# A change to a kernel

A Trainium2 kernel in Tile. Each change is traced through the code before it is run; then its result is given, and at the end why.

## The inputs

From the reference program:

~~~python
kernel_name = 'mk_hybrid_d2_jaxref_r8_e64ec9'
~~~

The reference program's inputs, by name, type and shape:

~~~text
L0_attn_a_hidden_states: float32 [4, 1024, 128]
L0_attn_a_Wq: float32 [128, 128]
L0_attn_a_Wf: float32 [128, 128]
L0_attn_a_Wi: float32 [128, 128]
L0_attn_a_Wo: float32 [128, 128]
L0_attn_b_Wq: float32 [128, 128]
L0_attn_b_Wk: float32 [128, 128]
L0_attn_b_Wv: float32 [128, 1024]
L0_attn_b_Wo: float32 [1024, 128]
L0_ffn_gate_weight: float32 [8, 128]
L0_ffn_ln_gamma: float32 [128]
L0_ffn_ln_beta: float32 [128]
L0_ffn_wi: float32 [8, 128, 512]
L0_ffn_wo: float32 [8, 512, 128]
L0_ffn_conf_w1: float32 [64, 128]
L0_ffn_conf_b1: float32 [64]
L0_ffn_conf_w2: float32 [1, 64]
L0_ffn_conf_b2: float32 [1]
L0_ffn_comp_w: float32 [1, 128]
L0_ffn_comp_b: float32 [1]
L1_attn_a_Wq: float32 [128, 128]
L1_attn_a_bq: float32 [128]
L1_attn_a_Wk: float32 [128, 128]
L1_attn_a_bk: float32 [128]
L1_attn_a_Wv: float32 [128, 128]
L1_attn_a_bv: float32 [128]
L1_attn_a_Wo: float32 [128, 128]
L1_attn_a_bo: float32 [128]
L1_attn_b_W_attn: float32 [128, 384]
L1_attn_b_b_attn: float32 [384]
L1_attn_b_W_proj: float32 [128, 128]
L1_attn_b_b_proj: float32 [128]
L1_attn_b_temperature: float32 [1]
L1_ffn_w1_w: float32 [512, 128]
L1_ffn_w1_s: float32 [512]
L1_ffn_w2_w: float32 [512, 128]
L1_ffn_w2_s: float32 [512]
L1_ffn_h1_w: float32 [512, 512]
L1_ffn_h1_s: float32 [512]
L1_ffn_h2_w: float32 [512, 512]
L1_ffn_h2_s: float32 [512]
L1_ffn_w3_w: float32 [128, 512]
L1_ffn_w3_s: float32 [128]
~~~

## The kernel

This version passes the check below. Parts that the changes do not touch are left out, as marked.

~~~python
import math
from collections import deque
from contextlib import ExitStack, contextmanager
from functools import partial
import numpy as np
import concourse.bass as bass
import concourse.tile as tile
from concourse import mybir
from concourse._compat import with_exitstack
from concourse.masks import make_identity
F32 = mybir.dt.float32
I32 = mybir.dt.int32
# ... lines 13 to 16 left out
P = 128
B, T = 4, 1024
NB = T // P
NT = B * NB
H = 16
DK = P // H
NE, CAP, NI = 8, 256, 512
NSLOT = NE * CAP
NH = 512
NEAR = 2 * NB + 4
EPS = 1e-5
BIG = 1e30
class Core:
    def __init__(self, ctx: ExitStack, tc: tile.TileContext):
        self.tc, self.nc = tc, tc.nc
        nc = tc.nc
        self.const = ctx.enter_context(tc.tile_pool(name="const", bufs=1))
        self.x = self.const.tile([P, NT, P], F32, name="x")
        self.ident = self.const.tile([P, P], F32, name="ident")
        make_identity(nc, self.ident)
        self.ones = self.const.tile([P, P], F32, name="ones")
        nc.gpsimd.memset(self.ones, 1.0)
        self.turn = 0
    @contextmanager
    def psum(self, name, singles, doubles):
        space = bass.MemoryType.PSUM
        with (
            self.tc.tile_pool(name=f"{name}_ps1", bufs=singles, space=space) as self.ps1,
            self.tc.tile_pool(name=f"{name}_ps2", bufs=doubles, space=space) as self.ps2,
        ):
            yield
# ... lines 48 to 57 left out
    def transpose(self, dst, srcs, scale=None):
        for i in range(0, len(srcs), 4):
            part = srcs[i : i + 4]
            ps = self.bank()
            for j, src in enumerate(part):
                self.nc.tensor.transpose(ps[:, j * P : (j + 1) * P], src, self.ident)
            n = len(part) * P
            if scale is None:
                self.evacuate(dst[:, i * P : i * P + n], ps[:, :n])
            else:
                self.nc.scalar.activation(dst[:, i * P : i * P + n], ps[:, :n], AF.Copy, scale=scale)
    def layernorm(self, pool, dst, src, n, scalar=False):
# ... lines 70 to 85 left out
        if scalar:
            nc.vector.scalar_tensor_tensor(c, mv[:, :, 0], -1.0, r, ALU.mult, ALU.mult)
            for t in range(n):
                nc.scalar.activation(
                    dst[:, t, :], src[:, t, :], AF.Identity, bias=c[:, t : t + 1], scale=r[:, t : t + 1]
# ... lines 91 to 96 left out
    def normed(self, pool, b, bufs=2):
        xn = pool.tile([P, NB, P], F32, tag="xn", name="xn", bufs=bufs)
        self.layernorm(pool, xn, self.x[:, b * NB : (b + 1) * NB, :], NB)
        xnT = pool.tile([P, T], F32, tag="xnT", name="xnT")
        self.transpose(xnT, [xn[:, t, :] for t in range(NB)])
        return xnT
    def load(self, pool, name, ap, engine=None):
        t = pool.tile(list(ap.shape), F32, tag=name, name=name)
        (engine or self.nc.sync).dma_start(t, ap)
        return t
    def add_to_x(self, t, ps):
        self.nc.vector.tensor_add(self.x[:, t, :], self.x[:, t, :], ps)
def gated_linear_attention(k: Core, wqf_d, wi_d, wo_rep_d, x_d, prepare, after):
    nc, tc = k.nc, k.tc
    scale = DK ** (-0.5)
    with tc.tile_pool(name="gla_w", bufs=1) as wp, tc.tile_pool(name="gla", bufs=2) as pool:
        for b in range(B):
# ... lines 114 to 117 left out
            if b == 0:
                wqf = k.load(wp, "gla_wqf", wqf_d, nc.scalar)
                wi = k.load(wp, "gla_wi", wi_d, nc.scalar)
                wo_rep = k.load(wp, "gla_wo", wo_rep_d, nc.scalar)
        wi_rep = wp.tile([P, DK, P], F32, name="wi_rep")
        cols = wi.rearrange("p (h j) -> p h j", j=DK)
        for j in range(DK):
            nc.gpsimd.tensor_copy(
                wi_rep[:, j, :].rearrange("p (h c) -> p h c", c=DK),
                cols[:, :, j : j + 1].to_broadcast([P, H, DK]),
            )
        prepare()
        ready = {}
        def front(b):
# ... lines 132 to 134 left out
            xnT = pool.tile([P, T], F32, tag="xnT", name="xnT")
# ... lines 136 to 138 left out
            for t in range(0, NB, 2):
# ... lines 140 to 159 left out
                for g in range(4):
                    nc.scalar.activation(e[:, g, :], e[:, g, :], AF.Copy, scale=ssum[:, g : g + 1])
                yield
            qT = pool.tile([P, T], F32, tag="qT", name="qT")
            k.transpose(qT, [sm[:, t, 0, :] for t in range(NB)], scale)
            aT = pool.tile([P, T], F32, tag="aT", name="aT")
            k.transpose(aT, [sm[:, t, 1, :] for t in range(NB)], 1.0)
            kT = pool.tile([P, T], F32, tag="kT", name="kT")
            nc.scalar.activation(kT, aT, AF.Copy, bias=1.0, scale=-1.0)
            ready[b] = xnT, qT, aT, kT
            yield
        def values(b, j):
            v = k.banks()
            for c in range(2):
                nc.tensor.matmul(
                    v[:, c * 512 : (c + 1) * 512],
                    lhsT=wi_rep[:, j, :],
                    rhs=ready[b][0][:, c * 512 : (c + 1) * 512],
# ... lines 178 to 181 left out
        columns = [(b, j) for b in range(B) for j in range(DK)]
        following = iter(())
        for _ in front(0):
# ... lines 185 to 187 left out
        for n in range(len(columns) + 2):
            if n < len(columns):
                b, j = columns[n]
                _, qT, aT, kT = ready[b]
                v = coming
                u = pool.tile([P, T], F32, tag="u", name="u")
# ... lines 194 to 201 left out
                if j == DK - 1:
# ... lines 203 to 205 left out
                s = pool.tile([P, T], F32, tag="s", name="s", bufs=4)
# ... lines 207 to 209 left out
                for _ in range(3):
                    next(following, None)
            if n >= 2:
# ... lines 213 to 216 left out
                for t in range(NB):
                    cut = slice(t * P, (t + 1) * P)
                    nc.tensor.matmul(
                        out[b][:, cut], lhsT=s[:, cut], rhs=wo_rep[:, j, :], start=(j == 0 and t % 4 == 0),
                        stop=(j == DK - 1), skip_group_check=True,
                    )
                if j == DK - 1:
                    rows = k.x[:, b * NB : (b + 1) * NB, :].rearrange("p t d -> p (t d)")
                    nc.vector.tensor_add(rows, rows, out.pop(b))
                    for _ in following:
                        pass
                    following = after(pool, b)
        for _ in following:
            pass
class Experts:
    def __init__(self, k: Core, pool, dram, gateT_d, gamma_d, beta_d, wi_d, wo_d):
        nc = k.nc
        self.gateT = k.load(pool, "gateT", gateT_d)
        self.gamma = k.load(pool, "gamma", gamma_d)
        self.beta = k.load(pool, "beta", beta_d)
        self.wi_d, self.wo_d = wi_d, wo_d
        self.less = pool.tile([P, NE], F32, name="less")
        nc.gpsimd.iota(
            self.less, [[1, NE]], base=-NE, channel_multiplier=0, allow_small_or_imprecise_dtypes=True
        )
        self.spare = pool.tile([P, NT], F32, name="spare")
        nc.gpsimd.iota(
            self.spare, [[P, NT]], base=NSLOT, channel_multiplier=1, allow_small_or_imprecise_dtypes=True
        )
        self.before = pool.tile([P, P], F32, name="before")
        nc.gpsimd.affine_select(
            out=self.before, in_=k.ones, pattern=[[1, P]], compare_op=ALU.is_ge, fill=0.0,
            base=-1, channel_multiplier=-1,
        )
        self.carry = pool.tile([P, NE, NB], F32, name="carry")
        nc.gpsimd.memset(self.carry, 1.0)
        nc.gpsimd.memset(self.carry[:, :, 0:1], 0.0)
        self.taken = pool.tile([P, NE], F32, name="taken")
        self.weight = pool.tile([P, NT], F32, name="weight")
        self.slot = pool.tile([P, NT], I32, name="slot")
        self.slots = dram.tile([NSLOT + NT * P, P], F32, name="slots")
        self.sent = []
        self.answers = [dram.tile([NSLOT, P], F32, name=f"answers{i}") for i in range(2)]
        zero = pool.tile([P, P], F32, name="zero")
        nc.gpsimd.memset(zero, 0.0)
        for i in range(NSLOT // P):
            nc.scalar.dma_start(self.slots[i * P : (i + 1) * P, :], zero)
    def load(self, k: Core, pool):
        return [
            (
                k.load(pool, f"wi{e}", self.wi_d[e]),
                k.load(pool, f"wo{e}", self.wo_d[e].rearrange("(c p) h -> p c h", p=P)),
            )
            for e in range(NE)
        ]
def dispatch(k: Core, m: Experts, pool, name, b, tags):
# ... lines 273 to 278 left out
    if b == 0:
        nc.vector.memset(m.taken, 0.0)
        m.sent.clear()
# ... lines 282 to 308 left out
    for to, i in ((z, 1), (x, 0)):
        for t in range(NB):
            nc.scalar.activation(
                to[:, t, :], x[:, t, :], AF.Identity, bias=shift[:, i, t : t + 1], scale=r[:, i, t : t + 1]
            )
        yield
    zT = pool.tile([P, T], F32, tag=tags[1], name="zT", bufs=1)
    for i in range(0, NB, 4):
        ps = k.bank()
        for j in range(4):
            nc.tensor.transpose(ps[:, j * P : (j + 1) * P], z[:, i + j, :], k.ident)
        nc.scalar.activation(zT[:, i * P : (i + 4) * P], ps, AF.Identity, bias=m.beta, scale=m.gamma)
# ... lines 321 to 331 left out
    top_b = top.unsqueeze(2).to_broadcast(shape)
    less_b = m.less.unsqueeze(1).to_broadcast(shape)
# ... lines 334 to 338 left out
    nc.vector.tensor_tensor(onehot, less_b, who.unsqueeze(2).to_broadcast(shape), ALU.is_equal)
# ... lines 340 to 343 left out
    ps = k.bank()
# ... lines 345 to 369 left out
    base = tile_of("base")
    nc.vector.tensor_scalar(base, who, float(NE), float(CAP), ALU.add, ALU.mult)
    spare = m.spare[:, cut]
    to = tile_of("to")
    nc.vector.tensor_add(to, base, rank)
    nc.vector.tensor_sub(to, to, spare)
    nc.vector.tensor_mul(to, to, keep)
    nc.vector.tensor_add(to, to, spare)
    to_i = pool.tile([P, NB], I32, tag="d_to_i", name="d_to_i", bufs=2)
    nc.vector.tensor_copy(to_i, to)
    nc.vector.tensor_mul(rank, rank, keep)
    nc.vector.tensor_add(base, base, rank)
    nc.vector.tensor_copy(m.slot[:, cut], base)
    yield
    for t in range(NB):
# ... lines 385 to 390 left out
        k.tc.declare_no_dep(sent.ins, group=f"sent_{name}", reason="rows of their own")
# ... lines 392 to 395 left out
def experts(k: Core, m: Experts, which, weights, pool):
    nc, x = k.nc, k.x
    answers = m.answers[which]
    for e, (wi, wo) in enumerate(weights):
        rows = slice(e * CAP, (e + 1) * CAP)
        given = pool.tile([P, CAP // P, P], F32, tag="given", name="given", bufs=NE)
        load = nc.sync.dma_start(given, m.slots[rows, :].rearrange("(a p) f -> p a f", p=P))
# ... lines 403 to 407 left out
        ps = k.bank()
        for a in range(CAP // P):
            nc.tensor.transpose(ps[:, a * P : (a + 1) * P], given[:, a, :], k.ident)
# ... lines 411 to 424 left out
        for a in range(CAP // P):
            for c in range(NI // P):
                nc.tensor.matmul(
                    ops[:, a * P : (a + 1) * P],
                    lhsT=hid[:, c, a * P : (a + 1) * P],
                    rhs=wo[:, c, :],
# ... lines 431 to 435 left out
        nc.scalar.dma_start(answers[rows, :].rearrange("(a p) f -> p a f", p=P), answer)
# ... lines 437 to 440 left out
            out_offset=None,
            in_=answers,
            in_offset=bass.IndirectOffsetOnAxis(ap=m.slot[:, t : t + 1], axis=0),
        )
        nc.vector.scalar_tensor_tensor(
            x[:, t, :], got, m.weight[:, t : t + 1], x[:, t, :], ALU.mult, ALU.add
        )
class Pairs:
    def __init__(self, k: Core, pool, dram, name, held, near):
# ... lines 450 to 499 stand in the diff
        q = self.q[n % self.held][rows, queries]
        kk = self.k_[n % self.held][rows, keys]
        lhsT, rhs = (q, kk) if stationary == "q" else (kk, q)
        self.k.nc.tensor.matmul(out, lhsT=lhsT, rhs=rhs, start=True, stop=stop, skip_group_check=True)
    def hide(self, ps, g):
        for a in range(2):
            part = self.halves[64 * g : 64 * g + 64, a]
            self.k.nc.tensor.matmul(
                ps, lhsT=part[:, 0, :], rhs=part[:, 1, :], start=False, stop=(a == 1),
                skip_group_check=True,
            )
    def maxima(self, n, pool, steps):
        k, nc = self.k, self.k.nc
        nm = pool.tile([P, 2, 2, NB], F32, tag="nm", name="nm", bufs=3)
        for i, c in steps:
            cols = min(512, (i + 1) * P - 512 * c)
            for g in range(2):
# ... lines 517 to 521 left out
                to = nm[:, c, g, i : i + 1]
                if i < 4 * (c + 1):
                    junk = pool.tile([P, 512], F32, tag="junk", name="junk", bufs=1)
                    nc.vector.tensor_tensor_reduce(
                        junk[:, :cols], ps[:, :cols], self.mask[:, 512 - cols :], -1.0, 3e38,
                        ALU.add, ALU.min, to,
                    )
                else:
                    nc.vector.tensor_reduce(to, ps[:, :cols], AX.X, ALU.max, negate=True)
            yield
        nc.vector.tensor_tensor(nm[:, 0, :, 4:], nm[:, 0, :, 4:], nm[:, 1, :, 4:], ALU.min)
        def finish():
            ps = k.bank()
            nc.tensor.transpose(ps[:16, :P], nm[:, 0].rearrange("p g i -> p (g i)"), k.ident)
# ... lines 536 to 539 left out
            for g in range(2):
                for r, part in enumerate((hi, lo)):
                    at = 64 * g + self.rows + r
                    nc.sync.dma_start(
                        self.q[n % self.held].bitcast(F32)[at : at + 1, :].rearrange("o (i c) -> o i c", c=P),
                        part.bitcast(F32)[g * NB : (g + 1) * NB, :],
# ... lines 546 to 549 left out
def softmax_attention(k: Core, pairs: Pairs, work, ps_e, scale, maxima, prologue, consume, hold, beside):
    nc = k.nc
    per = H // 2
    count = B * per
    def all_maxima():
        finish = None
        for n in range(count):
            pieces = maxima(n)
            next(pieces)
# ... lines 559 to 561 left out
            finish = yield from pieces
# ... lines 563 to 565 left out
    def some(n=1):
        for _ in range(min(n, len(later))):
# ... lines 568 to 570 left out
    for n in range(4):
        pairs.load(n)
    for _ in range(len(BY_QUERY) * 3):
        next(ahead, None)
    late = None
    for first in range(0, count, 2):
        if first % per == 2 and first // per + 1 < B:
            prologue(first // per + 1)
        for n in (first + 4, first + 5):
            if n < count:
                pairs.load(n)
        for c, j in BY_KEY:
# ... lines 583 to 585 left out
            for i in range(2):
                n = first + i
                ps = ps_e.tile([P, 2, 512], F32, tag="scores", name="scores")
                for g in range(2):
                    pairs.product(
# ... lines 591 to 593 left out
                if j >= 4 * c:
                    for g in range(2):
                        pairs.hide(ps[:, g, :P], g)
                tag = "e_first" if hold and j == 0 else "e"
                e = work.tile([P, 2, 512], F32, tag=tag, name=tag)
                nc.scalar.activation(e[:, :, :w], ps[:, :, :w], AF.Exp, scale=scale)
# ... lines 600 to 608 left out
    for part in late:
        later.extend(part() or ())
# ... lines 611 to 614 left out
def causal_attention(k: Core, pairs: Pairs, wq_d, wk_d, wv_d, wo_d, after):
# ... lines 616 to 618 left out
    with (
        tc.tile_pool(name="ca", bufs=1) as one,
        tc.tile_pool(name="ca_s", bufs=2) as two,
        tc.tile_pool(name="ca_e", bufs=4) as work,
        tc.tile_pool(name="ca_ps", bufs=4, space=space) as k.ps1,
        tc.tile_pool(name="ca_pse", bufs=1, space=space) as ps_e,
        tc.tile_pool(name="ca_pso", bufs=1, space=space) as ps_o,
    ):
        wq = k.load(one, "ca_wq", wq_d)
        wk = k.load(one, "ca_wk", wk_d)
        wv = k.load(one, "ca_wv", wv_d)
        wo = k.load(one, "ca_wo", wo_d)
        normal = {}
        def prologue(b):
            xnT = k.normed(two, b, 1)
            normal[b] = xnT
            for which, w in enumerate((wq, wk)):
                hi = two.tile([P, T], F32R, tag="hi", name="hi", bufs=1)
                lo = two.tile([P, T], F32R, tag="lo", name="lo", bufs=1)
# ... lines 638 to 643 left out
                pairs.lay_out(b, which, hi, lo)
# ... lines 645 to 647 left out
        held = {}
        def values(b, r):
            v = two.tile([P, NB, 4, dv], F32, tag="v", name="v")
            held[b, r] = v
            def piece(t):
                ps = k.bank()
                for i in range(2):
                    nc.tensor.matmul(
                        ps[:, i * 256 : (i + 1) * 256],
                        lhsT=normal[b][:, (t + i) * P : (t + i + 1) * P],
                        rhs=wv[:, r * 256 : (r + 1) * 256],
# ... lines 659 to 662 left out
        def project(b, r, c, ctxt):
            acc = held["acc", c]
            ps = k.bank()
            for i in range(2):
                nc.tensor.matmul(ps, lhsT=wo[:, r, i, :], rhs=ctxt[:, i, :], start=(i == 0), stop=(i == 1))
# ... lines 668 to 671 left out
        def add(b, c):
            ps = k.bank()
            for t in range(4):
                cut = slice(t * P, (t + 1) * P)
                nc.tensor.transpose(ps[:, cut], held["acc", c][:, cut], k.ident)
            at = b * NB + 4 * c
            rows = k.x[:, at : at + 4, :].rearrange("p t d -> p (t d)")
            nc.vector.tensor_add(rows, rows, ps)
        beside = deque()
        def follow(b):
            pieces = after(two, b)
            beside.extend([lambda: None, *([lambda: next(pieces, None)] * 12)])
        def consume(b, r, c, j, es):
            skip = max(j - 4 * c, 0) * P
            if j == 0:
                held["o"] = [ps_o.tile([P, 512], F32, tag=f"o{i}", name=f"o{i}") for i in range(2)]
                held["e"] = es
                if r == 0:
                    held["acc", c] = two.tile([P, 512], F32, tag=f"acc{c}", name=f"acc{c}", bufs=1)
            outs, v = held["o"], held[b, r]
            total = held["e"]
# ... lines 693 to 695 left out
            def product(which):
                for i in range(4):
                    nc.tensor.matmul(
                        outs[which][32 * i : 32 * i + 32, skip:],
                        lhsT=v[:, j, i, 32 * which : 32 * which + 32],
                        rhs=es[i // 2][:, i % 2, : 512 - skip],
# ... lines 702 to 707 left out
            def second():
                product(1)
                if j:
                    for i in range(2):
                        to = total[i][:, :, skip:]
                        nc.gpsimd.tensor_add(to, to, es[i][:, :, : 512 - skip])
# ... lines 714 to 728 left out
                def invert(t):
                    part = raw[:, 2, t * P : (t + 1) * P]
                    nc.vector.reciprocal(part, part)
                ctxt = two.tile([P, 2, 512], F32, tag="ctx", name="ctx")
# ... lines 733 to 741 left out
                return todo
            return first, second
        softmax_attention(
            k, pairs, work, ps_e, 1.0 / math.sqrt(DK), partial(pairs.maxima, pool=two, steps=BY_QUERY),
            prologue, consume, True, beside,
        )
def alibi_rows(k: Core, pairs: Pairs, qrows_d, krows_d):
    nc, tc = k.nc, k.tc
    with tc.tile_pool(name="aa_rows", bufs=2) as pool:
        krows = pool.tile([P, T], F32, tag="rows", name="krows")
# ... lines 752 to 774 stand in the diff
        tc.tile_pool(name="aa", bufs=1) as one,
        tc.tile_pool(name="aa_s", bufs=2) as two,
        tc.tile_pool(name="aa_e", bufs=4) as work,
        tc.tile_pool(name="aa_ps", bufs=3, space=space) as k.ps1,
# ... lines 779 to 801 stand in the diff
            for which, (w, bias) in enumerate(((wq, bq), (wk, bk))):
                hi = two.tile([P, T], F32R, tag="hi", name="hi", bufs=1)
                lo = two.tile([P, T], F32R, tag="lo", name="lo", bufs=1)
                for c in range(2):
                    cut = slice(c * 512, (c + 1) * 512)
                    ps = k.bank()
                    nc.tensor.matmul(ps, lhsT=w, rhs=xnT[:, cut], start=True, stop=True)
                    val = two.tile([P, 512], F32, tag="val", name="val")
                    if which == 0:
                        nc.vector.tensor_scalar(val, ps, bias, scale, ALU.add, ALU.mult)
                    else:
                        nc.vector.tensor_scalar(val, ps, bias, None, ALU.add)
                    nc.scalar.copy(hi[:, cut], val)
# ... lines 815 to 820 stand in the diff
                    nc.tensor.matmul(
                        ps[:, i * P : (i + 1) * P], lhsT=xnT[:, (t + i) * P : (t + i + 1) * P], rhs=wv,
                        start=True, stop=True,
                    )
                nc.scalar.copy(
                    v[:, t : t + 4, :, :DK], ps.rearrange("p (t h d) -> p t h d", t=4, d=DK)
                )
        held = {}
        def consume(b, r, c, j, es):
            skip = max(j - 4 * c, 0) * P
            end = j == 4 * c + 3
            if j == 0:
                held["o"] = ps_o.tile([P, 512], F32, tag="o", name="o")
                if r == 0:
                    held["ctx", c] = two.tile([P, 4, H, DK], F32, tag="ctx", name="ctx")
            o, ctxt, v = held["o"], held["ctx", c], vs[b % 2]
            if end:
                o_sb = two.tile([P, 512], F32, tag="o_sb", name="o_sb")
            def second():
                for i in range(4):
                    nc.tensor.matmul(
                        o[32 * i : 32 * i + 32, skip:],
                        lhsT=v[:, j, 4 * r + i, :],
                        rhs=es[i // 2][:, i % 2, : 512 - skip],
# ... lines 845 to 849 left out
                def divide():
                    ps = k.bank()
                    for i in range(4):
                        cut = slice(i * P, (i + 1) * P)
                        nc.tensor.transpose(ps[:, cut], o_sb[:, cut], k.ident)
                    got = ps.rearrange("p (t h d) -> p t h d", t=4, d=32)
                    sums = two.tile([P, 4, 4], F32, tag="sums", name="sums")
                    nc.vector.reciprocal(sums, got[:, :, :, DK])
                    nc.vector.tensor_mul(
                        ctxt[:, :, 4 * r : 4 * r + 4, :],
                        got[:, :, :, :DK],
                        sums.unsqueeze(3).to_broadcast([P, 4, 4, DK]),
# ... lines 862 to 865 left out
                def project():
                    ps = k.bank()
                    for i in range(4):
                        out = ps[:, i * P : (i + 1) * P]
                        nc.tensor.matmul(out, lhsT=cT[:, i * P : (i + 1) * P], rhs=wo, start=True, stop=False)
                        nc.tensor.matmul(out, lhsT=k.ones[0:1, :], rhs=bo, start=False, stop=True)
                    at = b * NB + 4 * c
                    rows = k.x[:, at : at + 4, :].rearrange("p t d -> p (t d)")
                    nc.vector.tensor_add(rows, rows, ps)
# ... lines 875 to 877 left out
        softmax_attention(
            k, pairs, work, ps_e, 1.0, partial(pairs.maxima, pool=two, steps=BY_QUERY), prologue, consume,
            False, deque(),
        )
class Rotary:
    def __init__(self, k: Core, pool, wq_d, bq_d, wqs_d, bqs_d, wkkv_d, bkkv_d, wo_d, bo_d, cosT_d, sinT_d, cos_d, sin_d, block_d):
        self.k = k
        self.wq = k.load(pool, "ra_wq", wq_d)
        self.wqs = k.load(pool, "ra_wqs", wqs_d)
        self.wkkv = k.load(pool, "ra_wkkv", wkkv_d)
        self.bq = k.load(pool, "ra_bq", bq_d)
        self.bqs = k.load(pool, "ra_bqs", bqs_d)
        self.bkkv = k.load(pool, "ra_bkkv", bkkv_d)
        self.wo = k.load(pool, "ra_wo", wo_d)
        self.bo = k.load(pool, "ra_bo", bo_d.partition_broadcast(P))
        self.cosT = k.load(pool, "ra_cosT", cosT_d, k.nc.scalar)
        self.sinT = k.load(pool, "ra_sinT", sinT_d, k.nc.scalar)
        self.cos = k.load(pool, "ra_cos", cos_d, k.nc.scalar)
        self.sin = k.load(pool, "ra_sin", sin_d, k.nc.scalar)
        self.block = k.load(pool, "ra_block", block_d, k.nc.scalar)
    def pieces(self, pool, b):
# ... lines 899 to 904 left out
        nc.gpsimd.tensor_add(x, x, self.bo.to_broadcast([P, NB, P]))
        xnT = pool.tile([P, T], F32, tag="ra_xnT", name="ra_xnT", bufs=1)
        k.transpose(xnT, [xn[:, t, :] for t in range(NB)])
        yield
        qT = pool.tile([P, T], F32, tag="ra_qT", name="ra_qT", bufs=1)
        for c in range(2):
            cut = slice(c * 512, (c + 1) * 512)
            ps = k.banks()
            for i, w in enumerate((self.wq, self.wqs)):
# ... lines 914 to 917 left out
            nc.vector.scalar_tensor_tensor(
                qT[:, cut], ps[:, :512], self.bq, self.cosT[:, cut], ALU.add, ALU.mult
            )
            nc.vector.scalar_tensor_tensor(
                other, ps[:, 512:], self.bqs, self.sinT[:, cut], ALU.add, ALU.mult
            )
            nc.gpsimd.tensor_add(qT[:, cut], qT[:, cut], other)
            yield
        kk = pool.tile([P, NB, P], F32, tag="ra_kk", name="ra_kk", bufs=1)
        v = pool.tile([P, NB, P], F32, tag="ra_v", name="ra_v", bufs=1)
        for t in range(NB):
            ps = k.bank()
            nc.tensor.matmul(
                ps[:, : 3 * P], lhsT=xnT[:, t * P : (t + 1) * P], rhs=self.wkkv, start=True, stop=False
# ... lines 932 to 939 stand in the diff
                yield
        ps = k.bank()
        for t in range(NB):
            nc.tensor.matmul(
                ps[:, :P], lhsT=v[:, t, :], rhs=kk[:, t, :], start=(t == 0), stop=(t == NB - 1)
            )
        vk = pool.tile([P, P], F32, tag="ra_vk", name="ra_vk", bufs=1)
        nc.vector.tensor_mul(vk, ps[:, :P], self.block)
        yield
        ps = k.bank()
        nc.tensor.matmul(ps[:, :P], lhsT=vk, rhs=self.wo, start=True, stop=True)
# ... lines 951 to 953 left out
        for i in range(0, NB, 4):
# ... lines 955 to 960 left out
            rows = x[:, i : i + 4, :].rearrange("p t d -> p (t d)")
            nc.vector.tensor_add(rows, rows, ps)
        yield
class Dense:
    def __init__(self, k: Core, weights_d):
        self.inexact = k.const.tile([1, 1], I32, name="inexact")
        self.weights_d = dict(zip(("w1", "w2", "h1", "h2", "w3"), weights_d))
    def look(self, k: Core, pool):
# ... lines 969 to 973 left out
        for i, part in enumerate(parts):
            n = part.shape[1]
            w = pool.tile([P, 512], F32, tag="ff_look", name="ff_look")
            nc.sync.dma_start(w[:, :n], part)
# ... lines 978 to 986 left out
        ps = k.bank()
        nc.tensor.transpose(ps[:1, :P], each, k.ident)
# ... lines 989 to 993 left out
    def ready(self, k: Core, pool, loads, s1_d, s2_d, t1_d, t2_d, s3_d):
        self.s1 = k.load(pool, "ff_s1", s1_d)
        self.s2 = k.load(pool, "ff_s2", s2_d)
        self.t1 = k.load(pool, "ff_t1", t1_d)
        self.t2 = k.load(pool, "ff_t2", t2_d)
        self.s3 = k.load(pool, "ff_s3", s3_d)
        self.short = {}
        for name, w in self.load(k, loads).items():
            short = pool.tile(list(w.shape), F32R, name=f"ff_{name}s")
            self.short[name] = short
            for c in range(w.shape[1]):
                k.nc.scalar.copy(short[:, c, :], w[:, c, :])
    def load(self, k: Core, pool):
        return {
            name: k.load(pool, f"ff_{name}", ap.rearrange("(c p) o -> p c o", p=P))
            for name, ap in self.weights_d.items()
        }
def dense_layer(k: Core, f: Dense, name, before=None, out_d=None):
    flag = k.nc.values_load(f.inexact[0:1, 0:1], min_val=0, max_val=1)
    with k.tc.If(flag == 0) as whole:
        dense_parts(k, f, name, True, before, out_d)
    with whole.Else():
        dense_parts(k, f, name, False, before, out_d)
def dense_parts(k: Core, f: Dense, name, exact, before, out_d):
# ... lines 1018 to 1021 left out
    with tc.tile_pool(name=f"ff_{name}{n_parts}", bufs=2) as pool, tc.tile_pool(name=f"ff_{name}{n_parts}w", bufs=1) as wp:
        w = f.short if exact else f.load(k, wp)
# ... lines 1024 to 1028 left out
        def norm(b):
# ... lines 1030 to 1033 left out
            to = parts("xnT", [P, T], 1)
            for i in range(0, NB, 4):
                ps = k.bank()
                for j in range(4):
                    nc.tensor.transpose(ps[:, j * P : (j + 1) * P], xn[:, i + j, :], k.ident)
                split([t[:, i * P : (i + 4) * P] for t in to], ps)
            normal[b] = to
            yield
        def split(to, value, pool_does=False):
            if pool_does:
                nc.gpsimd.tensor_copy(to[0], value)
            else:
                nc.scalar.copy(to[0], value)
            if exact:
                (nc.gpsimd if pool_does else nc.vector).tensor_sub(to[1], value, to[0].bitcast(F32))
        def product(ps, weights, inputs):
            steps = [(c, i) for c in range(len(inputs)) for i in range(n_parts)]
            for s, (c, i) in enumerate(steps):
                nc.tensor.matmul(
                    ps, lhsT=weights[:, c, :], rhs=inputs[c][i], start=(s == 0), stop=(s == len(steps) - 1)
                )
        def lot(n):
            b, half = divmod(n, 2)
            following = norm(b + 1) if half and b + 1 < B else iter(())
            if n == 0:
                for _ in norm(0):
# ... lines 1060 to 1062 left out
            for o in range(nc_h):
                ps = k.banks()
                for i, which in enumerate(("w1", "w2")):
                    product(
                        ps[:, i * 512 : (i + 1) * 512],
                        w[which][:, :, o * P : (o + 1) * P],
# ... lines 1069 to 1071 left out
                nc.scalar.activation(gate, ps[:, :512], AF.Silu, scale=f.s1[:, o : o + 1])
                to = gate if exact else h[0][:, o, :]
                nc.vector.scalar_tensor_tensor(
                    to, ps[:, 512:], f.s2[:, o : o + 1], gate, ALU.mult, ALU.mult
# ... lines 1076 to 1080 left out
            for which, s in (("h1", f.t1), ("h2", f.t2)):
                nxt = parts("h", [P, nc_h, 512], 3)
                for o in range(nc_h):
                    ps = k.bank()
                    product(
                        ps, w[which][:, :, o * P : (o + 1) * P],
# ... lines 1087 to 1090 left out
                    nc.scalar.activation(val, ps, AF.Gelu, scale=s[:, o : o + 1])
                    if exact:
                        if o % 2:
                            nc.gpsimd.tensor_copy(hi, val)
                        else:
                            nc.scalar.activation(hi, ps, AF.Gelu, scale=s[:, o : o + 1])
# ... lines 1097 to 1103 left out
            nc.scalar.activation(y, ps, AF.Copy, scale=f.s3)
            yield
            ps = k.bank()
            for t in range(4):
                nc.tensor.transpose(ps[:, t * P : (t + 1) * P], y[:, t * P : (t + 1) * P], k.ident)
            at = b * NB + half * 4
            rows = k.x[:, at : at + 4, :]
            nc.vector.tensor_add(
                rows.rearrange("p t d -> p (t d)"), rows.rearrange("p t d -> p (t d)"), ps
            )
            if out_d is not None:
                nc.sync.dma_start(
                    out_d[b, cut, :].rearrange("(t p) d -> p t d", p=P), rows
# ... lines 1117 to 1122 left out
        for _ in range(16):
            next(ahead, None)
        lots = [lot(n) for n in range(2 * B)]
        for tick in range(5 * B + 2):
            for lane in range(2):
                n, stage = divmod(tick - 2 * lane, 5)
                if 0 <= n < B:
                    next(lots[2 * n + lane])
                next(ahead, None)
@with_exitstack
# ... lines 1133 to 1139 stand in the diff
        f = Dense(k, [a[n] for n in _DENSE])
        def beside_gla(pool, b):
            yield from dispatch(k, m[0], pool, "0", b, ("d_z", "d_zT"))
            if b == 0:
                yield from f.look(k, pool)
        def prepare():
            m.append(
                Experts(k, wp, dram, a["gateT"], a["gamma"], a["beta"], a["moe_wi"], a["moe_wo"])
            )
            weights.append(m[0].load(k, side))
        with k.psum("first", 2, 3):
            gated_linear_attention(
                k, a["gla_wqf"], a["gla_wi"], a["gla_wo"], a["x"], prepare, beside_gla,
            )
        with tc.tile_pool(name="ca_pairs", bufs=1) as rows:
            pairs = Pairs(k, rows, dram, "ca", 6, 1)
            with k.psum("moe0", 4, 2), tc.tile_pool(name="moe0", bufs=2) as pool:
                experts(k, m[0], 0, weights[0], pool)
            first.close()
            causal_attention(
# ... lines 1160 to 1182 stand in the diff
    "ra_wq", "ra_bq", "ra_wqs", "ra_bqs", "ra_wkkv", "ra_bkkv", "ra_wo", "ra_bo",
    "ra_cosT", "ra_sinT", "ra_cos", "ra_sin", "ra_block",
]
_ALIBI = [
    "aa_wq", "aa_wk", "aa_wv", "aa_bq", "aa_bk", "aa_bv", "aa_wo", "aa_bo", "aa_temp",
]
def _split(v):
    v = np.asarray(v, np.float32)
    hi = ((v.view(np.uint32) + np.uint32(0x800)) & np.uint32(0xFFFFF000)).view(np.float32)
    return hi, (v - hi).astype(np.float32)
def _alibi_rows():
    start = 2.0 ** (-(2.0 ** (-(math.log2(H) - 3))))
    slopes = np.float32([start * start**i for i in range(H)])
    tile_of, place = np.divmod(np.arange(T), P)
    q = np.zeros((H, NEAR, T), np.float32)
    kk = np.zeros((NEAR, T), np.float32)
    steps = P * (np.arange(NB)[:, None] - tile_of[None, :])
    q[:, :NB], q[:, NB : 2 * NB] = _split(slopes[:, None, None] * steps.astype(np.float32))
    kk[:NB] = kk[NB : 2 * NB] = tile_of[None, :] == np.arange(NB)[:, None]
    q[:, 2 * NB], q[:, 2 * NB + 1] = (s[:, None] for s in _split(slopes))
    kk[2 * NB : 2 * NB + 2] = place
    q[:, 2 * NB + 2], q[:, 2 * NB + 3] = _split(-slopes[:, None] * place.astype(np.float32))
    kk[2 * NB + 2 :] = 1.0
    return q, kk
def _swapped(w):
    return w.reshape(*w.shape[:-1], -1, 2)[..., ::-1].reshape(w.shape)
def _columns(v):
    return v.reshape(-1, P).T
def _rotary_tables():
    freqs = (1.0 / np.float32(10000.0) ** np.arange(0, DK, 2, dtype=np.float32)).astype(np.float32)
    angles = np.arange(T, dtype=np.float32)[:, None] * freqs[None, :]
    cos = np.repeat(np.cos(angles), 2, axis=1)
    sin = np.repeat(np.sin(angles), 2, axis=1) * np.tile(np.float32([-1.0, 1.0]), DK // 2)
# ... lines 1216 to 1222 stand in the diff
    wo = i["L0_attn_a_Wo"].reshape(H, 1, DK, P)
    qrows, krows = _alibi_rows()
    a = {
        "x": i["L0_attn_a_hidden_states"],
        "gla_wqf": np.concatenate([i["L0_attn_a_Wq"], i["L0_attn_a_Wf"]], axis=1),
        "gla_wi": i["L0_attn_a_Wi"],
        "gla_wo": np.broadcast_to(wo, (H, DK, DK, P)).reshape(P, DK, P),
        "gateT": i["L0_ffn_gate_weight"].T,
        "gamma": i["L0_ffn_ln_gamma"][:, None],
        "beta": i["L0_ffn_ln_beta"][:, None],
# ... lines 1233 to 1235 left out
        "ca_wk": i["L0_attn_b_Wk"],
        "ca_wv": i["L0_attn_b_Wv"],
        "ca_wo": i["L0_attn_b_Wo"].reshape(4, 4, 2, 32, P).transpose(1, 3, 0, 2, 4).reshape(P, 4, 2, P),
        "ra_wq": ra["Wq"],
        "ra_bq": ra["bq"][:, None],
        "ra_wqs": _swapped(ra["Wq"]),
        "ra_bqs": _swapped(ra["bq"])[:, None],
        "ra_wkkv": np.concatenate([ra["Wk"], _swapped(ra["Wk"]), ra["Wv"]], axis=1),
        "ra_bkkv": np.concatenate([ra["bk"], _swapped(ra["bk"]), ra["bv"]])[None, :],
        "ra_wo": ra["Wo"],
# ... lines 1246 to 1253 stand in the diff
        "aa_wv": wa[:, 2 * P :],
        "aa_bq": ba[:P, None],
        "aa_bk": ba[P : 2 * P, None],
        "aa_bv": ba[2 * P :, None],
        "aa_wo": i["L1_attn_b_W_proj"],
        "aa_bo": i["L1_attn_b_b_proj"][None, :],
        "aa_temp": i["L1_attn_b_temperature"],
        "aa_qrows": qrows,
        "aa_krows": krows,
        "ff_w1": i["L1_ffn_w1_w"].T,
        "ff_s1": _columns(i["L1_ffn_w1_s"]),
        "ff_w2": i["L1_ffn_w2_w"].T,
        "ff_s2": _columns(i["L1_ffn_w2_s"]),
        "ff_h1": i["L1_ffn_h1_w"].T,
        "ff_t1": _columns(i["L1_ffn_h1_s"]),
        "ff_h2": i["L1_ffn_h2_w"].T,
        "ff_t2": _columns(i["L1_ffn_h2_s"]),
        "ff_w3": i["L1_ffn_w3_w"].T,
# ... lines 1272 to 1274 left out
def kernel(**inputs):
# ... lines 1276 to 1285 left out
    out = nc.dram_tensor("out_0_dram", (B, T, P), F32, kind="ExternalOutput").ap()
# ... lines 1287 to 1290 left out
~~~

## The check

Each version is built for the chip and then run in the instruction-level simulator with its race detector on. The run must end, and the outputs must be finite and agree with the reference within bounds. A version can fail by a data race, a semaphore race, a deadlock, NaN or inf, wrong values, a read of memory that it has not written, or a refusal by the build. The simulator fills memory that was never written with NaN and refuses most reads of bytes that still belong to an earlier tile. Tile gives a tile its slot at its first write; tiles of one tag take their slots in the order in which the code first writes them, while other ready work may be reordered; a deadlock over slots is found when the kernel is built.

## Change 1, to the kernel above

~~~diff
--- before.py
+++ after.py
@@ -450,50 +450,52 @@
         nc = k.nc
         self.k, self.name, self.at, self.held = k, name, near, held
         self.rows = 62
+        self.by_head = near > 1
         self.q = [pool.tile([P, T], F32R, name=f"{name}_q{i}") for i in range(held)]
         self.k_ = [pool.tile([P, T], F32R, name=f"{name}_k{i}") for i in range(held)]
         for t in self.q:
             nc.gpsimd.memset(t.bitcast(F32), 0.0)
         for t in self.k_:
             nc.gpsimd.memset(t.bitcast(F32), 1.0)
-        full = pool.tile([P, 2, P], F32, name="full")
-        nc.gpsimd.memset(full, 0.0)
-        nc.gpsimd.tensor_copy(full[:, 0, :], k.ident)
-        nc.gpsimd.affine_select(
-            out=full[:, 1, :], in_=full[:, 1, :], pattern=[[1, P]], compare_op=ALU.is_ge,
-            fill=-BIG, base=0, channel_multiplier=-1,
-        )
+        self.halves = pool.tile([P, 2, 2, P], F32R, name="halves")
+        with k.tc.tile_pool(name=f"{name}_set", bufs=1) as tmp:
+            full = tmp.tile([P, 2, P], F32, name="full")
+            nc.gpsimd.memset(full, 0.0)
+            nc.gpsimd.tensor_copy(full[:, 0, :], k.ident)
+            nc.gpsimd.affine_select(
+                out=full[:, 1, :], in_=full[:, 1, :], pattern=[[1, P]], compare_op=ALU.is_ge,
+                fill=-BIG, base=0, channel_multiplier=-1,
+            )
+            low = tmp.tile([P, 2, P], F32R, name="low")
+            nc.gpsimd.tensor_copy(low, full)
+            for g in range(2):
+                for a in range(2):
+                    nc.scalar.dma_start(
+                        self.halves.bitcast(F32)[64 * g : 64 * g + 64, a, :, :],
+                        low.bitcast(F32)[64 * a : 64 * a + 64, :, :],
+                    )
         self.mask = pool.tile([P, 512], F32, name="mask")
         nc.gpsimd.memset(self.mask, 0.0)
         nc.gpsimd.affine_select(
             out=self.mask, in_=self.mask, pattern=[[-1, 512]], compare_op=ALU.is_ge, fill=-BIG,
             base=512 - P, channel_multiplier=1,
         )
-        low = pool.tile([P, 2, P], F32R, name="low")
-        nc.gpsimd.tensor_copy(low, full)
-        self.halves = pool.tile([P, 2, 2, P], F32R, name="halves")
-        for g in range(2):
-            for a in range(2):
-                nc.scalar.dma_start(
-                    self.halves.bitcast(F32)[64 * g : 64 * g + 64, a, :, :],
-                    low.bitcast(F32)[64 * a : 64 * a + 64, :, :],
-                )
         self.images = [
-            [dram.tile([H, DK, 4, T], F32, name=f"{name}_{s}{i}") for s in "qk"] for i in range(2)
+            [dram.tile([H, near + 4 * DK, T], F32, name=f"{name}_{s}{i}") for s in "qk"] for i in range(2)
         ]
     def lay_out(self, b, which, hi, lo):
-        rows = self.images[b % 2][which].rearrange("h d a t -> (h d) a t")
+        rows = self.images[b % 2][which][:, self.at :, :].rearrange("h (d a) t -> h d a t", a=4)
         for a in range(4):
             part = (lo if a >= 2 else hi) if which == 0 else (lo if a % 2 else hi)
-            self.k.nc.sync.dma_start(rows[:, a, :], part.bitcast(F32))
+            self.k.nc.sync.dma_start(rows[:, :, a, :], part.bitcast(F32))
     def load(self, n):
         b, p = divmod(n, H // 2)
         for which, tiles in ((0, self.q), (1, self.k_)):
+            skip = self.at if which or not self.by_head else 0
             for g in range(2):
-                at = 64 * g + self.at
                 self.k.nc.sync.dma_start(
-                    tiles[n % self.held].bitcast(F32)[at : at + 4 * DK, :],
-                    self.images[b % 2][which][2 * p + g].rearrange("d a t -> (d a) t"),
+                    tiles[n % self.held].bitcast(F32)[64 * g + skip : 64 * g + self.at + 4 * DK, :],
+                    self.images[b % 2][which][2 * p + g, skip:, :],
                 )
     def product(self, out, n, g, queries, keys, stationary, last, stop=True):
         rows = slice(64 * g, 64 * g + self.rows + 2 * last)
@@ -752,23 +754,32 @@
         nc.scalar.dma_start(krows[:NEAR, :], krows_d)
         krows_r = pool.tile([P, T], F32R, tag="rows_r", name="krows_r")
         nc.gpsimd.tensor_copy(krows_r[:NEAR, :], krows[:NEAR, :])
-        for h in range(H):
-            at = 64 * (h % 2)
-            nc.sync.dma_start(
-                pairs.k_[h // 2].bitcast(F32)[at : at + NEAR, :], krows_r.bitcast(F32)[:NEAR, :]
-            )
+        for i, t in enumerate(pairs.k_):
+            for g in range(2):
+                (nc.sync if g else nc.scalar).dma_start(
+                    t.bitcast(F32)[64 * g : 64 * g + NEAR, :], krows_r.bitcast(F32)[:NEAR, :]
+                )
         for h in range(0, H, 4):
             qrows = pool.tile([P, T], F32, tag="rows", name="qrows")
             nc.scalar.dma_start(qrows[: 4 * NEAR, :], qrows_d[h : h + 4].rearrange("h r t -> (h r) t"))
             qrows_r = pool.tile([P, T], F32R, tag="rows_r", name="qrows_r")
             nc.gpsimd.tensor_copy(qrows_r[: 4 * NEAR, :], qrows[: 4 * NEAR, :])
-            for i in range(4):
-                at = 64 * (i % 2)
+            for i in range(2):
                 nc.sync.dma_start(
-                    pairs.q[(h + i) // 2].bitcast(F32)[at : at + NEAR, :],
-                    qrows_r.bitcast(F32)[i * NEAR : (i + 1) * NEAR, :],
+                    pairs.images[i][0][h : h + 4, :NEAR, :], qrows_r.bitcast(F32)[: 4 * NEAR, :]
                 )
-def alibi_attention(k: Core, pairs: Pairs, wq_d, wk_d, wv_d, bq_d, bk_d, bv_d, wo_d, bo_d, temp_d):
+class AlibiWeights:
+    def __init__(self, k: Core, pool, wq_d, wk_d, wv_d, bq_d, bk_d, bv_d, wo_d, bo_d, temp_d):
+        self.wq = k.load(pool, "aa_wq", wq_d)
+        self.wk = k.load(pool, "aa_wk", wk_d)
+        self.wv = k.load(pool, "aa_wv", wv_d)
+        self.bq = k.load(pool, "aa_bq", bq_d)
+        self.bk = k.load(pool, "aa_bk", bk_d)
+        self.bv = k.load(pool, "aa_bv", bv_d)
+        self.wo = k.load(pool, "aa_wo", wo_d)
+        self.bo = k.load(pool, "aa_bo", bo_d)
+        self.scale = k.load(pool, "aa_scale", temp_d.partition_broadcast(P))
+def alibi_attention(k: Core, pairs: Pairs, weights: AlibiWeights):
     nc, tc = k.nc, k.tc
     space = bass.MemoryType.PSUM
     with (
@@ -779,23 +790,16 @@
         tc.tile_pool(name="aa_pse", bufs=2, space=space) as ps_e,
         tc.tile_pool(name="aa_pso", bufs=1, space=space) as ps_o,
     ):
-        wq = k.load(one, "aa_wq", wq_d)
-        wk = k.load(one, "aa_wk", wk_d)
-        wv = k.load(one, "aa_wv", wv_d)
-        bq = k.load(one, "aa_bq", bq_d)
-        bk = k.load(one, "aa_bk", bk_d)
-        bv = k.load(one, "aa_bv", bv_d)
-        wo = k.load(one, "aa_wo", wo_d)
-        bo = k.load(one, "aa_bo", bo_d)
-        scale = k.load(one, "aa_scale", temp_d.partition_broadcast(P))
+        wq, wk, wv, wo = weights.wq, weights.wk, weights.wv, weights.wo
+        bq, bk, bv, bo, scale = weights.bq, weights.bk, weights.bv, weights.bo, weights.scale
         nc.vector.reciprocal(scale, scale)
         nc.vector.tensor_scalar_mul(scale, scale, 1.0 / math.sqrt(DK))
         ps = k.bank()
         nc.tensor.matmul(ps[:1, :P], lhsT=bv, rhs=wo, start=True, stop=True)
         nc.vector.tensor_add(bo, bo, ps[:1, :P])
         vs = [one.tile([P, NB, H, 32], F32, name=f"v{i}") for i in range(2)]
-        for v in vs:
-            nc.gpsimd.memset(v, 0.0)
+        def clear(v):
+            nc.gpsimd.memset(v[:, :, :, DK:], 0.0)
             nc.gpsimd.memset(v[:, :, :, DK : DK + 1], 1.0)
         def prologue(b):
             xnT = k.normed(two, b, 1)
@@ -815,6 +819,8 @@
                     nc.gpsimd.tensor_sub(lo[:, cut], val, hi[:, cut].bitcast(F32))
                 pairs.lay_out(b, which, hi, lo)
             v = vs[b % 2]
+            if b < 2:
+                clear(v)
             for t in range(0, NB, 4):
                 ps = k.bank()
                 for i in range(4):
@@ -932,8 +938,12 @@
             )
             nc.tensor.matmul(ps[:, : 3 * P], lhsT=k.ones[0:1, :], rhs=self.bkkv, start=False, stop=True)
             ks = pool.tile([P, P], F32, tag="ra_ks", name="ra_ks", bufs=2)
-            nc.vector.tensor_mul(kk[:, t, :], ps[:, :P], self.cos[:, t, :])
-            nc.vector.tensor_mul(ks, ps[:, P : 2 * P], self.sin[:, t, :])
+            for to, at, table in ((kk[:, t, :], 0, self.cos), (ks, P, self.sin)):
+                nc.vector.tensor_mul(
+                    to.rearrange("p (h d) -> p h d", d=DK),
+                    ps[:, at : at + P].rearrange("p (h d) -> p h d", d=DK),
+                    table[:, t, :].unsqueeze(1).to_broadcast([P, H, DK]),
+                )
             nc.scalar.copy(v[:, t, :], ps[:, 2 * P : 3 * P])
             nc.gpsimd.tensor_add(kk[:, t, :], kk[:, t, :], ks)
             if t % 4 == 3:
@@ -1133,7 +1143,8 @@
 def kernel_body(ctx: ExitStack, tc: tile.TileContext, a: dict, out: bass.AP):
     k = Core(ctx, tc)
     dram = ctx.enter_context(tc.tile_pool(name="dram", bufs=1, space=bass.MemoryType.DRAM))
-    with tc.tile_pool(name="moe_w", bufs=1) as wp:
+    wp = ctx.enter_context(tc.tile_pool(name="moe_w", bufs=1))
+    if True:
         m, weights = [], []
         first = ExitStack()
         side = first.enter_context(tc.tile_pool(name="moe0_w", bufs=1, side="right"))
@@ -1160,23 +1171,24 @@
                 k, pairs, a["ca_wq"], a["ca_wk"], a["ca_wv"], a["ca_wo"],
                 lambda pool, b: dispatch(k, m[0], pool, "1", b, ("d_z", "d_zT")),
             )
+        rows = ctx.enter_context(tc.tile_pool(name="aa_pairs", bufs=1))
+        pairs = Pairs(k, rows, dram, "aa", 6, NEAR)
+        alibi_rows(k, pairs, a["aa_qrows"], a["aa_krows"])
+        weights = AlibiWeights(k, rows, *(a[n] for n in _ALIBI))
         with (
             k.psum("moe1", 4, 2), tc.tile_pool(name="moe1", bufs=2) as pool,
-            tc.tile_pool(name="moe1_w", bufs=1) as weights,
+            tc.tile_pool(name="moe1_w", bufs=1) as side,
         ):
-            experts(k, m[0], 1, m[0].load(k, weights), pool)
-    with tc.tile_pool(name="ff_w", bufs=1) as wp:
-        with tc.tile_pool(name="ff_load", bufs=1) as loads:
-            f.ready(k, wp, loads, *(a[n] for n in _SCALES))
-        with k.psum("third", 4, 2), tc.tile_pool(name="ra", bufs=1) as pool:
-            rotary = Rotary(k, pool, *(a[n] for n in _ROTARY))
-            dense_layer(k, f, "0", rotary.pieces)
-        with tc.tile_pool(name="aa_pairs", bufs=1) as rows:
-            pairs = Pairs(k, rows, dram, "aa", H // 2, NEAR)
-            alibi_rows(k, pairs, a["aa_qrows"], a["aa_krows"])
-            alibi_attention(k, pairs, *(a[n] for n in _ALIBI))
-        with k.psum("fourth", 4, 2):
-            dense_layer(k, f, "1", None, out)
+            experts(k, m[0], 1, m[0].load(k, side), pool)
+        with tc.tile_pool(name="ff_w", bufs=1) as wp:
+            with tc.tile_pool(name="ff_load", bufs=1) as loads:
+                f.ready(k, wp, loads, *(a[n] for n in _SCALES))
+            with k.psum("third", 4, 2), tc.tile_pool(name="ra", bufs=1) as pool:
+                rotary = Rotary(k, pool, *(a[n] for n in _ROTARY))
+                dense_layer(k, f, "0", rotary.pieces)
+            alibi_attention(k, pairs, weights)
+            with k.psum("fourth", 4, 2):
+                dense_layer(k, f, "1", None, out)
 _DENSE = ["ff_w1", "ff_w2", "ff_h1", "ff_h2", "ff_w3"]
 _SCALES = ["ff_s1", "ff_s2", "ff_t1", "ff_t2", "ff_s3"]
 _ROTARY = [
@@ -1216,7 +1228,7 @@
     return np.tile(cos, (1, H)).astype(np.float32), np.tile(sin, (1, H)).astype(np.float32)
 def _layout(i):
     cos, sin = _rotary_tables()
-    by_tile = lambda t: t.reshape(NB, P, P).transpose(1, 0, 2)
+    by_tile = lambda t: t.reshape(NB, P, -1).transpose(1, 0, 2)
     block = np.kron(np.eye(H), np.ones((DK, DK))) / math.sqrt(DK)
     wa, ba = i["L1_attn_b_W_attn"], i["L1_attn_b_b_attn"]
     ra = {n: i[f"L1_attn_a_{n}"] for n in ("Wq", "bq", "Wk", "bk", "Wv", "bv", "Wo", "bo")}
@@ -1246,8 +1258,8 @@
         "ra_bo": ra["bo"][None, :],
         "ra_cosT": cos.T,
         "ra_sinT": sin.T,
-        "ra_cos": by_tile(cos),
-        "ra_sin": by_tile(sin),
+        "ra_cos": by_tile(cos[:, :DK]),
+        "ra_sin": by_tile(sin[:, :DK]),
         "ra_block": block.astype(np.float32),
         "aa_wq": wa[:, :P],
         "aa_wk": wa[:, P : 2 * P],
~~~

### Trace

**Step 1. The diff, hunk by hunk.**
- `Pairs.__init__`: adds `by_head`. `full` and `low` move to a short-lived pool `{name}_set`, and `halves` is made first. Each DRAM image changes from `[H, DK, 4, T]` to `[H, near + 4 * DK, T]`.
- `lay_out`: writes image rows from `self.at` on through a 4-D view.
- `load`: copies either the whole head image or the part after `skip`.
- `alibi_rows`: bias rows for k go to every `k_` tile. Bias rows for q go to the DRAM images.
- `AlibiWeights`: nine loads move out of `alibi_attention`.
- `alibi_attention`: the full memset of `v` becomes `clear(v)`, called for b 0 and 1.
- `Rotary.pieces`: two multiplies use a broadcast `[P, DK]` table. `_layout` ships only 8 columns.
- `kernel_body`: `moe_w` and `aa_pairs` live to the end. `held` for "aa" goes from 8 to 6.

**Step 2. Temporary pool in `Pairs`.** Who reads `low` after its pool closes? The four `nc.scalar.dma_start` into `halves` stand inside the `with`, so the tile's release depends on them, and a later owner of those bytes waits. `g, a` covers (0,0), (0,1), (1,0), (1,1): partitions 0–63 and 64–127, both a planes, so `halves` is fully written. `full` is written by memset, then `tensor_copy` of ident, then `affine_select`, all before `low` is copied. `mask` reads nothing from `full`, so moving it is harmless.

**Step 3. Image geometry for "ca".** near = 1, so an image has 1 + 32 = 33 rows. `[:, 1:, :]` leaves 32 rows, and `(d a)` with a=4 gives d=8. The row for (d, a) is 1 + 4d + a, matching the former `(d a)` order. `load` has `by_head` False, so skip = 1 and the target is partitions 64g+1 to 64g+32, 32 rows from `[2 * p + g, 1:, :]`. Image row 0 is never written; is it read? No: both sides skip it.

**Step 4. Image geometry for "aa".** near = NEAR = 2·8+4 = 20, so there are 52 rows. For q, skip = 0 and partitions 64g to 64g+51 receive all 52 rows. For k, skip = 20 and partitions 64g+20 to 64g+51 receive image rows 20–51. Image k rows 0–19 are unwritten and unread. Image q rows 0–19 must be written before `load(0)`: `alibi_rows` loops h = 0, 4, 8, 12 and i = 0, 1, writing `pairs.images[i][0][h : h + 4, :NEAR, :]`, hence all 16 heads of both images. `lay_out` only rewrites rows from 20, so the bias survives batches 2 and 3. Partitions 52–61 keep zero in q and one in k, contributing zero.

**Step 5. DMA shapes.** `rows[:, :, a, :]` is `[16, 8, 1024]`, while the source is `[128, 1024]`; likewise `[4, 20, 1024]` against `[80, 1024]`. Does the builder insist on equal shapes? The passing `finish` sends `[8, 128]` into a `[1, 8, 128]` view, so ranks need not match, but that extra dimension is a singleton. The counts agree: 131072 and 131072, 81920 and 81920, in the same (h d) and (h r) order. The SBUF side stays a plain partition-leading pattern, so the Trainium skill's DMA warning about later dims stepping partitions (DMA: Bandwidth & Descriptors) concerns only the SBUF pattern as written, and here the split is on the DRAM side. A refusal over the shapes remains a small open risk.

**Step 6. `held` = 6 for "aa".** Formerly tile n % 8 equalled the head pair, so fixed bias rows worked. Now pair n=6 uses tile 0, and n=8 (batch 1, p=0) uses tile 2. The bias rows for q come with each load of head `2 * p + g`, and those for k do not depend on the head: `for i, t in enumerate(pairs.k_)` with both g fills all six. The loop loads `first + 4` and `first + 5`. At first = 2 it loads 6 and 7 into tiles 0 and 1, whose pairs 0 and 1 were issued in the previous trip; Tile orders the overwrite after those reads. At first = 26, loads 30 and 31 take tiles 0 and 1, last used by pairs 24 and 25. At first = 30 nothing is loaded.

Do maxima run too far ahead? The initial advance is `len(BY_QUERY) * 3`, pairs 0–2, with 0–3 loaded; the causal stage already uses 6 with the same driver. `finish` writes partitions 62–63, outside the 52 loaded.

**Step 7. Image reuse across batches.** `prologue(1)` runs at first = 2, and the loads of 8 and 9 at first = 4, so they follow it. `prologue(2)`, at first = 10, overwrites images[0], whose last loads (6, 7) were issued at first = 2. Dependencies on the DRAM tiles order both.

**Step 8. `clear(v)`.** Which columns of `v` are unwritten? Columns 8–31 get zero, column 8 then gets one, both on GpSimd with Tile tracking the overlap. Columns 0–7 are filled by `nc.scalar.copy(v[:, t : t + 4, :, :DK]` for t = 0 and 4, all eight blocks. Batches 2 and 3 retain columns 8–31 from batches 0 and 1. No NaN remains.

**Step 9. Rotary tables.** `np.tile(cos, (1, H))` has period 8, so `cos[:, :DK]` loses nothing. `reshape(NB, P, -1).transpose(1, 0, 2)` gives `[128, 8, 8]`; `table[:, t, :].unsqueeze(1)` broadcasts to `[128, 16, 8]`, matching `(h d)` columns. Each multiply has one PSUM input and one SBUF input, which the PSUM page's limit of one PSUM tensor input permits. `ks` and `kk[:, t, :]` are both fully written before the GpSimd add.

**Step 10. Weights and names.** `_ALIBI` order is wq, wk, wv, bq, bk, bv, wo, bo, temp, equal to the constructor's. `scale` is inverted in place once, as `alibi_attention` is called once. `prepare` closes over `wp`, `side` and `weights`; it is called inside the GLA stage, before any of those names is rebound.

**Step 11. SBUF space.** "aa" pairs now stay live through the first dense layer: 12 tiles of 4 KiB, halves and mask 2 KiB each, weights a few KiB, about 55 KiB. The alibi stage itself shrinks by 16 KiB of tiles. In the first dense layer, x and constants are 17 KiB, ff_w about 22 KiB, rotary weights about 14 KiB (7.5 KiB less by the narrow tables) and rotary pieces about 24 KiB, with the `h` tag at 3 buffers of 8 KiB per part. Several dense tiles are in left-out lines, so the total cannot be formed; it may come near the roughly 208 KiB usable.

**Step 12. Weighing.** No race, stale read or wrong index was found. The riskiest new access is the q load of image rows 0–19, closed by `pairs.images[i][0][h : h + 4, :NEAR, :]` running over both images and all heads. What remains is a build refusal for space in the first dense layer, or over unequal DMA shapes. The forecast is a pass.

Verdict before the run: it passes the check (chance of passing: 80 in 100).

### Result

The version passed the check.

## Why change 1 passed

A near version produced NaN or inf:

~~~text
NonfiniteError: ca_q0_2009 has 1024 nan elements, 3.0303030303030303%
~~~

From that version to this one:

~~~diff
--- before.py
+++ after.py
@@ -451,4 +451,5 @@
         self.k, self.name, self.at, self.held = k, name, near, held
         self.rows = 62
+        self.by_head = near > 1
         self.q = [pool.tile([P, T], F32R, name=f"{name}_q{i}") for i in range(held)]
         self.k_ = [pool.tile([P, T], F32R, name=f"{name}_k{i}") for i in range(held)]
@@ -491,5 +492,5 @@
         b, p = divmod(n, H // 2)
         for which, tiles in ((0, self.q), (1, self.k_)):
-            skip = self.at if which else 0
+            skip = self.at if which or not self.by_head else 0
             for g in range(2):
                 self.k.nc.sync.dma_start(
~~~

The place that the near version shows to be easy to break is the new image layout. Each image is now `[H, near + 4 * DK, T]`, and `lay_out` writes only rows from `self.at` on. With "ca", near is 1, so row 0 of each head's image is never written: causal attention has no counterpart to `alibi_rows`, which fills rows 0–19 of the q images for "aa".

The line that keeps it right is `skip = self.at if which or not self.by_head else 0`. For "ca", `by_head` is False, so both q and k loads start at image row 1 and land on partitions 64g+1 to 64g+32; partition 64g keeps its memset value.

The near version had `skip = self.at if which else 0`, so the q load took all 33 rows, the unwritten one included. Its message fits exactly: 1024 NaN elements in `ca_q0` are one row of T, and 1024 of 33 × 1024 is 3.0303 %, one row of the 33 loaded. For "aa" row 0 is written for all heads and both images, so loading from row 0 is sound there. The rule that unwritten memory is NaN comes from the stated simulator behaviour, and the shapes come from the code.

On a chip. No chip run of this version is shown, and a pass in the simulator leaves that open.

The trace in hindsight. The forecast was right. Step 3 decided it: it asked whether image row 0 is read for "ca" and closed that with `by_head` False and skip 1, exactly what the near version's message confirms. Step 4 closed the matching risk for "aa".

Step 12 names as riskiest "the q load of image rows 0–19, closed by" the alibi writes. That is a judgement and not a false statement, but the near run shows that the "ca" row 0, closed by the `skip` line, was also one line from failing. No step of the trace turned out false.

Step 11 rested on left-out dense tiles, and step 5 left the unequal DMA shapes open; the build's acceptance settles both. Step 6's use of the causal stage as precedent rested partly on left-out lines of the driver.

To carry over. When a scratch layout shared by two users, each with buffers of its own, gains rows that only one user fills, check for each user that the load's row range stays within the rows that user writes.
